# A change to a kernel

A Trainium2 kernel in raw Bass. Each change is traced through the code before it is run; then its result is given, and at the end why.

## The inputs

From the reference program:

~~~python
kernel_name = 'mk_seq_postln_d2_jaxref_r8_9c2f17'
~~~

The reference program's inputs, by name, type and shape:

~~~text
L0_attn_hidden_states: float32 [4, 512, 256]
L0_attn_Wq: float32 [2048, 256]
L0_attn_bq: float32 [2048]
L0_attn_Wk: float32 [512, 256]
L0_attn_bk: float32 [512]
L0_attn_Wv: float32 [512, 256]
L0_attn_bv: float32 [512]
L0_attn_Wo: float32 [256, 2048]
L0_ffn_select_weight: float32 [8, 256, 8]
L0_ffn_select_mean_diff: float32 [8, 256]
L0_ffn_imp_center: float32 [8]
L0_ffn_imp_slope: float32 [8]
L0_ffn_lora_update: float32 [8, 256, 8]
L0_ffn_lora_degen: float32 [8, 256, 8]
L0_ffn_bias_w: float32 [8, 256]
L0_ffn_debias_w: float32 [8, 256]
L1_attn_Wq: float32 [256, 256]
L1_attn_Wk: float32 [256, 256]
L1_attn_Wv: float32 [256, 256]
L1_attn_Wo: float32 [256, 256]
L1_attn_bo: float32 [256]
L1_ffn_G: float32 [256, 8]
L1_ffn_gate_w: float32 [8, 32, 256]
L1_ffn_up_w: float32 [8, 32, 256]
L1_ffn_down_w: float32 [8, 256, 32]
L1_ffn_lora_A: float32 [8, 16, 256]
L1_ffn_lora_B: float32 [8, 256, 16]
~~~

## The kernel

This version passes the check below. Parts that the changes do not touch are left out, as marked.

~~~python
from contextlib import ExitStack
import concourse.bass as bass
from concourse import mybir
F32 = mybir.dt.float32
F32R = mybir.dt.float32r
ALU = mybir.AluOpType
ACT = mybir.ActivationFunctionType
AX = mybir.AxisListType
P = 128
B, T, D = 4, 512, 256
KD = D // P
NT = T // P
# ... lines 13 to 26 left out
H1, DH1 = 16, 16
# ... lines 28 to 50 left out
def at_least(eng, sem, value):
    if not isinstance(value, int) or value > 0:
        eng.wait_ge(sem, value)
# ... lines 54 to 57 left out
        self.eng, self.sem, self.base, self.n = eng, sem, each * b, 0
# ... lines 59 to 73 left out
def no_piece(stage, n):
# ... lines 75 to 77 left out
def layer0_attention(nc, a, kept, ctx):
    with ExitStack() as memory:
# ... lines 80 to 83 left out
        def sem(name):
            return ctx.enter_context(nc.semaphore(name))
# ... lines 86 to 101 left out
        stage = sq[:, 0:12, :].rearrange("p (s c) n -> p s (c n)", s=3)
# ... lines 103 to 114 left out
        wo_in, x_in, xT_in = sem("wo_in"), sem("x_in"), sem("xT_in")
        stage_in = [sem(f"stage_in{s}") for s in range(3)]
        w_hi_ready, w_lo_ready = sem("w_hi_ready"), sem("w_lo_ready")
# ... lines 118 to 128 left out
        bc_done, scaled, s_hi_ready = sem("bc_done"), sem("scaled"), sem("s_hi_ready")
# ... lines 130 to 142 left out
        def sync(sp):
            sp.dma_start(stage[:, 0, :], a["wkvT0"]).then_inc(stage_in[0], 16)
# ... lines 145 to 148 left out
            for k in range(KD):
                sp.dma_start(stage[:, 1 + k, :], a["wqT0"][:, k]).then_inc(stage_in[1 + k], 16)
# ... lines 151 to 153 left out
            sp.dma_start(wo[:, :, :], a["woT0"]).then_inc(wo_in, 16)
# ... lines 155 to 171 left out
        def gpsimd(pool, beside):
# ... lines 173 to 187 left out
            def body(b, to_keep, beside=no_piece):
# ... lines 189 to 194 left out
                for n in range(1, H0, 2):
# ... lines 196 to 198 left out
                    beside("scaled", n)
# ... lines 200 to 204 left out
        def tensor(pe, beside):
# ... lines 206 to 232 left out
            def q_bank_free(b, kind, n):
                k = USE[kind, n]
                if k < 3:
                    at_least(pe, scaled, H0 * b)
                elif USES[k - 3][0] == "query":
                    pe.wait_ge(sq_ready, H0 * b + USES[k - 3][1] + 1)
                else:
                    pe.wait_ge(scaled, H0 * b + USES[k - 3][1] + 1)
# ... lines 241 to 275 left out
            def factor(b, n):
# ... lines 277 to 281 left out
                for q in range(HALVES):
                    mm = pe.matmul(q_bank("factor", n)[:, q * TH:(q + 1) * TH], pick[:, HALVES * h + q:HALVES * h + q + 1].broadcast_to([P, P]),
# ... lines 284 to 301 left out
            pe.wait_ge(w_lo_ready, 1)
            pe.wait_ge(w_hi_ready, 1)
            def body(b, first, beside=no_piece):
                pe.wait_ge(xT_hi_ready, KD * (b + 1))
                pe.wait_ge(xT_lo_ready, KD * (b + 1))
                for t in range(NT):
                    key_value(b, t)
                    beside("key", t)
                if first:
                    state(b)
                    pe.wait_ge(w_hi_ready, len(W_STAGES))
                    pe.wait_ge(w_lo_ready, len(W_STAGES))
# ... lines 314 to 318 left out
                pe.wait_ge(wo_in, 16)
# ... lines 320 to 352 left out
        def scalar(act, beside):
# ... lines 354 to 373 left out
            def scaled_hi(b, n):
                act.wait_ge(scaled, H0 * b + n + 1)
                at_least(act, y_done, H0 * b + max(0, n - 2))
                act.activation(s_hi[:, n % 3, :], sq[:, n, :], ACT.Copy).then_inc(s_hi_ready, 1)
            def split_weights(s):
                act.wait_ge(stage_in[s], 16)
                act.activation(w_parts(s)[0], stage[:, s, :], ACT.Copy).then_inc(w_hi_ready, 1)
# ... lines 381 to 386 left out
            def body(b, first, more, beside=no_piece):
                for t in range(NT):
# ... lines 389 to 395 left out
                    beside("key", t)
# ... lines 397 to 429 left out
        def vector(dve, beside):
# ... lines 431 to 438 left out
            def split_weights(s):
                dve.wait_ge(w_hi_ready, s + 1)
                hi, lo = w_parts(s)
                dve.tensor_tensor(lo, stage[:, s, :], hi.bitcast(F32), ALU.subtract).then_inc(w_lo_ready, 1)
            def key_value(b, last, beside):
                for t in range(NT):
# ... lines 445 to 458 left out
                    beside("key", t)
# ... lines 460 to 470 left out
            def scaled_lo(b, n):
                dve.wait_ge(s_hi_ready, H0 * b + n + 1)
                dve.wait_ge(scaled, H0 * b + n + 1)
                dve.tensor_tensor(s_lo[:, n % 3, :], sq[:, n, :], s_hi[:, n % 3, :].bitcast(F32), ALU.subtract).then_inc(s_lo_ready[0], 1)
            def scale(b, n):
                dve.wait_ge(bc_done, H0 * b + n + 1)
                dve.wait_ge(sq_ready, H0 * b + n + 1)
                dve.tensor_tensor(sq[:, n, :], sq[:, n, :], q_bank("factor", n)[:, :], ALU.mult).then_inc(scaled, 1)
# ... lines 479 to 505 left out
            def body(b, last, more, beside=no_piece):
# ... lines 507 to 520 left out
                for g in range(G0):
                    dst = ksel[:, g, :, :].rearrange("p j c -> p (j c)")
                    for r in range(2):
                        cp = dve.tensor_copy(dst[:, 16 * r:16 * r + (2 * HALVES - 1) * 33 + 1:33], bank_a[1][:, g:g + 1].broadcast_to([P, 2 * HALVES]))
# ... lines 525 to 573 left out
        first.y_done, first.q_done, first.scaled, first.v_ready, first.sk_ready, first.zk_ready = y_done, q_done, scaled, v_ready, sk_ready, zk_ready
# ... lines 575 to 579 left out
def over_last(x, n):
    return x.rearrange("p (a o) -> p a o", o=1).broadcast_to([x.shape[0], x.shape[1], n])
def over_tiles(x):
    return x.rearrange("p (o n) -> p o n", o=1).broadcast_to([P, NT, x.shape[1]])
def update_attention_experts(nc, a, kept, out, first):
    with ExitStack() as ctx:
        def sb(name, shape, dt=F32, parts=P):
            return ctx.enter_context(nc.sbuf_tensor(name, [parts] + shape, dt))
        def sem(name):
            return ctx.enter_context(nc.semaphore(name))
# ... lines 590 to 596 left out
        half, ones_row, ones_row_ready = kept.half, kept.ones_row, sem("ones_row_ready")
        rstd1, xf, ssq, pr, gt, gmax, kmax, keep = kept.rstd1, kept.xf, kept.ssq, kept.pr, kept.gt, kept.gmax, kept.kmax, kept.keep
# ... lines 599 to 601 left out
        v = sb("v1", [2, NT, H1, 32])
# ... lines 603 to 619 left out
        ln = {i: {"bn": sb(f"ln{i}_bn", [NT, 6]), "tmp": sb(f"ln{i}_tmp", [NT, 3]), "mean_neg": sb(f"ln{i}_mean_neg", [NT]), "shift": sb(f"ln{i}_shift", [NT]), "var": sb(f"ln{i}_var", [NT]),
                  "rstd": sb(f"ln{i}_rstd", [NT])} for i in (3, 4)}
        ln[2] = kept.ln2
        side = [ctx.enter_context(nc.psum_tensor(f"side{i}", [P, 512], F32)) for i in range(2)]
        side_k = [x[:, :].rearrange("p (k n) -> p k n", k=KD) for x in side]
        side_t = side_k
        bank_s = [ctx.enter_context(nc.psum_tensor(f"bank_s{i}", [P, 512], F32)) for i in range(2)]
        bank_st = [ctx.enter_context(nc.psum_tensor(f"bank_st{i}", [P, 512], F32)) for i in range(2)]
        bank_c = ctx.enter_context(nc.psum_tensor("bank_c", [P, 512], F32))
        bank_t = ctx.enter_context(nc.psum_tensor("bank_t", [P, 512], F32))
        banks = {0: side[0], 1: side[1], "n": bank_st[1]}
        def selection(b, i):
            return "n" if b == 0 else i
        def by_k(home):
            return banks[home][:, :].rearrange("p (k n) -> p k n", k=KD)
        last_banks = ((side[1], side[0]), (bank_s[0], bank_s[1]), (bank_st[0], bank_st[1]), (bank_c, bank_t))
        tile_banks = tuple(bank[:, 0:D] for bank in bank_s + bank_st)
        def half_tiles(i):
            return slice(2 * i, 2 * i + 2)
        def half_tokens(i):
            return slice(2 * P * i, 2 * P * (i + 1))
        wo_in, raw_in = sem("wo1_in"), kept.raw_in
        w_hi_ready, w_lo_ready = sem("w1_hi_ready"), sem("w1_lo_ready")
        half_ready, zeros_ready, v_ones_ready, k_ones_in = sem("half_ready"), sem("zeros_ready"), sem("v_ones_ready"), sem("k_ones_in")
        fprod_ready, fsum_done, fconst_ready = sem("fprod_ready"), sem("fsum_done"), sem("fconst_ready")
        rstd1_ready, x1_ready = sem("rstd1_ready"), sem("x1_ready")
        x1T_done, x1T_ready, ssq_ready = sem("x1T_done"), sem("x1T_ready"), sem("ssq_ready")
        pr_done, pr_ready, gate_step, zc_ready, ge_ready, gate_ready, hm_ready = (
            sem("pr_done"), sem("pr_ready"), sem("gate_step"), sem("zc_ready"), sem("ge_ready"), sem("gate_ready"), sem("hm_ready"))
        hmT_done, hmT_ready, up_done, r2_ready = sem("hmT_done"), sem("hmT_ready"), sem("up_done"), sem("r2_ready")
        bn_ready, merge_step, var_ready, rstd_ready, shift_ready, x_ready = (
            {i: sem(f"ln{i}_{n}_ready") for i in (2, 3, 4)} for n in ("bn", "merge", "var", "rstd", "shift", "x"))
        x2T_done, x2T_hi_ready, x2T_lo_ready, x2_kept = sem("x2T_done"), sem("x2T_hi_ready"), sem("x2T_lo_ready"), sem("x2_kept")
        qk_done, qk_hi_ready, qk_lo_ready = sem("qk_done"), sem("qk_hi_ready"), sem("qk_lo_ready")
        stack_in = [sem("stack_in0"), sem("stack_in1")]
        vp_done, v_ready = sem("vp_done"), sem("v1_ready")
        s_done, max_ready = sem("s_done"), sem("max_ready")
        nmax_hi_ready, nmax_lo_ready = sem("nmax_hi_ready"), sem("nmax_lo_ready")
        maxT_done, sh_ready, shift_in = sem("maxT_done"), sem("sh_ready"), sem("shift_in")
        st_done, p_ready, pv_done = sem("st_done"), sem("p_ready"), sem("pv_done")
        ct_ready, ctT_done, rsum_ready, cx_ready = sem("ct_ready"), sem("ctT_done"), sem("rsum_ready"), sem("cx_ready")
        wo_done, r3_ready = sem("wo_done"), sem("r3_ready")
        x3T_done, x3T_hi_ready, x3T_lo_ready = sem("x3T_done"), sem("x3T_hi_ready"), sem("x3T_lo_ready")
        up_in_done, gate_in_done = sem("up_in_done"), sem("gate_in_done")
        th_ready, uw_ready, sg_ready, hid_ready = sem("th_ready"), sem("uw_ready"), sem("sg_ready"), sem("hid_ready")
        lgT_done, lgT_ready, lg_done = sem("lgT_done"), sem("lgT_ready"), sem("lg_done")
        route_step, rel_ready, re_ready, w_ready = sem("route_step"), sem("rel_ready"), sem("re_ready"), sem("w_ready")
# ... lines 667 to 681 left out
        def _(sp):
            first.sync(sp)
            def load_stack(b, i):
                half_, keys = divmod(i, 2)
                stack = ks if keys else qs
                base = ROW_TILE * half_
                hi_rows, lo_row = ((0, DH1), 2 * DH1) if keys else ((0, 2 * DH1), DH1)
                def rows_out(src, row):
                    sp.dma_start(stack[base + row:base + row + DH1, b % 2, :, :].bitcast(F32),
                                 src[:, i % 2, :].bitcast(F32)).then_inc(stack_in[half_], 16)
                at_least(sp, st_done, 64 * (b - 1))
                sp.wait_ge(qk_hi_ready, 4 * b + i + 1)
                for row in hi_rows:
                    rows_out(qk_hi, row)
                sp.wait_ge(qk_lo_ready, 4 * b + i + 1)
                rows_out(qk_lo, lo_row)
            def shift(b, g):
                sp.wait_ge(sh_ready, 4 * b + g + 1)
                heads = slice(4 * (g % 2), 4 * (g % 2) + 4)
                for i in range(2):
                    row = ROW_TILE * (g // 2) + ROWS_S + i
                    sp.dma_start(qs[row:row + 1, b % 2, heads, :].bitcast(F32), sh[4 * i:4 * i + 4, :].bitcast(F32)).then_inc(shift_in, 16)
            def store(b):
                sp.wait_ge(x_ready[4], NT * (b + 1))
                sp.dma_start(out.rearrange("b (c p h) d -> b p c (h d)", p=P, h=2)[b],
                             xk[:, b % 2, :, :].rearrange("p (c h) d -> p c (h d)", h=2)).then_inc(stored[b % 2], 16)
            def body(b):
                shift(b, 1)
                if b + 1 < B:
                    load_stack(b + 1, 0)
                    load_stack(b + 1, 1)
                shift(b, 2)
                if b + 1 < B:
                    load_stack(b + 1, 2)
                    load_stack(b + 1, 3)
                shift(b, 3)
                if b > 1:
                    store(b - 2)
                if b + 1 < B:
                    shift(b + 1, 0)
            def key_ones(parity):
                for half_ in range(2):
                    row = ROW_TILE * half_ + ROWS_S
                    sp.dma_start(ks[row:row + 2, parity, :, :].rearrange("p h (c m) -> p (h c) m", m=P).bitcast(F32),
                                 ones_row[:, :].rearrange("p (o m) -> p o m", o=1).broadcast_to([2, H1 // 2 * NT, P]).bitcast(F32)).then_inc(k_ones_in, 16)
# ... lines 727 to 739 stand in the diff
            for c in range(2):
                sp.wait_ge(x_ready[4], NT * (B - 1) + 2 * (c + 1))
                sp.dma_start(out[B - 1, c * 2 * P:(c + 1) * 2 * P].rearrange("(p h) d -> p (h d)", h=2),
                             xk[:, (B - 1) % 2, 2 * c:2 * c + 2, :].rearrange("p h d -> p (h d)")).then_inc(stored[(B - 1) % 2], 16)
            sp.wait_ge(stored[0], 16 * (B // 2))
            sp.wait_ge(stored[1], 16 * (B // 2 + 1))
        @block.gpsimd
        def _(pool):
            def rstd_x1(first_b, last_b):
                part = slice(NT * first_b, NT * last_b)
                pool.wait_ge(half_ready, 1)
                pool.wait_ge(first.stats_ready, last_b)
                pool.tensor_tensor(rstd1[:, part].rearrange("p (t o) -> p t o", o=1), stats[:, part, 1:2],
                                   half[:, part].rearrange("p (t o) -> p t o", o=1), ALU.pow).then_inc(rstd1_ready, last_b - first_b)
            def normalize_first():
                pool.wait_ge(rstd1_ready, 1)
                pool.wait_ge(first.res_kept, 1)
                for t in range(NT):
                    pool.tensor_scalar(xf[:, t, :], tile(xs, 0, t), tile(stats, 0, t)[:, 0:1], rstd1[:, t:t + 1], ALU.add, ALU.mult).then_inc(x1_ready, 1)
            def split_weights(i, n0, n1, hi, lo):
                pool.wait_ge(w_hi_ready, i + 1)
                pool.tensor_tensor(lo[:, :, :].rearrange("p k n -> p (k n)"), raw[:, n0:n1],
                                   hi[:, :, :].rearrange("p k n -> p (k n)").bitcast(F32), ALU.subtract).then_inc(w_lo_ready, 1)
            def rstd(i, b):
# ... lines 764 to 766 left out
                pool.tensor_tensor(ln[i]["shift"][:, :], ln[i]["mean_neg"][:, :], ln[i]["rstd"][:, :], ALU.mult).then_inc(shift_ready[i], 1)
            def hidden_update(b):
                pool.wait_ge(gate_ready, b + 1)
                for t in range(NT):
                    pool.tensor_tensor(hm[:, t, 0:E0 * R0].rearrange("p (n r) -> p n r", r=R0),
                                       pr[:, t, E0 * S0:E0 * (S0 + R0)].rearrange("p (n r) -> p n r", r=R0),
                                       over_last(hm[:, t, E0 * R0:U0], R0), ALU.mult).then_inc(hm_ready, 1)
            def keep_x2(b):
                pool.wait_ge(x2T_done, 2 * (b + 1))
                pool.wait_ge(kept.update_in, 32)
                pool.tensor_tensor(tiles(xs, b), xf[:, :, :], over_tiles(bo[:, :]), ALU.add).then_inc(x2_kept, 1)
            def body(b):
# ... lines 779 to 781 left out
                    rstd_x1(2, 3)
                if b > 0:
                    rstd(3, b - 1)
                if b + 1 < B:
                    keep_x2(b + 1)
                if b > 1:
                    rstd(4, b - 2)
                if b + 2 < B:
                    hidden_update(b + 2)
                if b == 0:
                    rstd_x1(3, 4)
                if b + 1 == B:
                    rstd(4, b - 1)
            def beside(stage, n):
                if stage == "setup":
                    pool.memset(half[:, :], -0.5).then_inc(half_ready, 1)
                if stage == "start":
                    rstd_x1(0, 2)
                    normalize_first()
# ... lines 801 to 816 stand in the diff
            rstd(4, B - 1)
        @block.tensor
        def _(pe):
            last_read = {}
            def take(bank):
                if bank in last_read:
                    pe.wait_ge(*last_read[bank])
            def turn(src, done, ready, b, i, home):
                pe.wait_ge(ready, NT * b + 2 * i + 2)
                take(home)
                for t in range(2):
                    for k in range(KD):
                        mm = pe.transpose(by_k(home)[:, k, t * P:(t + 1) * P], src[:, 2 * i + t, k * P:(k + 1) * P], ident[:, :])
                mm.then_inc(done, 1)
            def turn_x1(b, i):
                turn(xf, x1T_done, x1_ready, b, i, selection(b, i))
                last_read[selection(b, i)] = (x1T_ready, 2 * b + i + 1)
            def select(b, i):
                pe.wait_ge(x1T_ready, 2 * b + i + 1)
# ... lines 836 to 839 left out
                        mm = pe.matmul(by_k(selection(b, i))[:, t, 0:W0], x1T[:, k, tok:tok + P], fw[:, k, :], start=k == 0, stop=k == KD - 1)
                mm.then_inc(pr_done, 1)
                last_read[selection(b, i)] = (pr_ready, 2 * b + i + 1)
            def turn_hm(b):
                pe.wait_ge(hm_ready, NT * (b + 1))
                take(0)
                for t in range(NT):
                    mm = pe.transpose(side[0][0:U0, t * P:(t + 1) * P], hm[:, t, :], ident[:, :])
                mm.then_inc(hmT_done, 1)
                last_read[0] = (hmT_ready, b + 1)
            def update(b, i):
                pe.wait_ge(hmT_ready, b + 1)
                take(i)
                for t in range(2):
                    tok = (2 * i + t) * P
                    mm = pe.matmul(side_t[i][:, t, :], hmT[:, tok:tok + P], down0[:, :], start=True, stop=True)
                mm.then_inc(up_done, 1)
                last_read[i] = (r2_ready, NT * b + 2 * i + 2)
            def turn_x2(b, i):
# ... lines 859 to 864 stand in the diff
                cols = slice(first, first + P)
                n = 0
                for k in range(KD):
                    for lhs, rhs in split_passes(wqkv_hi[:, k, cols], wqkv_lo[:, k, cols], x2T_hi[:, k, :], x2T_lo[:, k, :]):
                        mm = pe.matmul(side[i % 2][:, :], lhs, rhs, start=n == 0, stop=n == 3 * KD - 1)
                        n += 1
                mm.then_inc(qk_done, 1)
                last_read[i % 2] = (qk_lo_ready, 4 * b + i + 1)
            def value(b, i):
                pe.wait_ge(x2T_lo_ready, 2 * (b + 1))
                take(i)
                for t in range(2):
                    tok = slice((2 * i + t) * P, (2 * i + t + 1) * P)
                    n = 0
                    for k in range(KD):
                        for lhs, rhs in split_passes(x2T_hi[:, k, tok], x2T_lo[:, k, tok], wqkv_hi[:, k, 2 * D:], wqkv_lo[:, k, 2 * D:]):
                            mm = pe.matmul(side_t[i][:, t, :], lhs, rhs, start=n == 0, stop=n == 3 * KD - 1)
                            n += 1
                mm.then_inc(vp_done, 1)
                last_read[i] = (v_ready, 2 * b + i + 1)
            def heads_of(h, rows_):
                first = ROW_TILE * (h // (H1 // 2))
                return slice(first, first + rows_), h % (H1 // 2)
            def score(b, h, t):
                if h % 8 == 0 and t == 0:
                    pe.wait_ge(stack_in[h // 8], 16 * STACK_DMAS * (b + 1))
                u = 4 * h + t
                at_least(pe, max_ready, 64 * b + u - 1)
                part, slot = heads_of(h, ROWS_S)
                pe.matmul(bank_s[u % 2][:, :], qs[part, b % 2, slot, t * P:(t + 1) * P], ks[part, b % 2, slot, :],
                          start=True, stop=True).then_inc(s_done, 1)
            def turn_max(b, g):
                pe.wait_ge(nmax_lo_ready, 4 * b + g + 1)
                take("t")
                for t in range(NT):
                    mm = pe.transpose(bank_t[0:8, t * P:(t + 1) * P], nmax_parts[:, t, :].bitcast(F32), ident[:, :])
                mm.then_inc(maxT_done, 1)
# ... lines 902 to 907 stand in the diff
                at_least(pe, p_ready, 64 * b + u - 1)
                part, slot = heads_of(h, ROWS_ST)
                pe.matmul(bank_st[u % 2][:, :], ks[part, b % 2, slot, kt * P:(kt + 1) * P], qs[part, b % 2, slot, :],
                          start=True, stop=True).then_inc(st_done, 1)
            def context(b, s):
                g, kt = divmod(s, 4)
                if s == 0:
                    pe.wait_ge(v_ready, 2 * (b + 1))
                    pe.wait_ge(v_ones_ready, 1)
                if kt == 0:
                    at_least(pe, ct_ready, 4 * b + g)
                pe.wait_ge(p_ready, 64 * b + 4 * s + 4)
                for j in range(4):
                    mm = pe.matmul(bank_c[32 * j:32 * j + 32, :], v[:, b % 2, kt, 4 * g + j, :], probs[:, (4 * s + j) % SLOTS, :],
                                   start=kt == 0, stop=kt == 3)
                mm.then_inc(pv_done, 1)
            def turn_context(b, g):
                pe.wait_ge(ct_ready, 4 * b + g + 1)
                take("t")
                for t in range(NT):
                    mm = pe.transpose(bank_t[:, t * P:(t + 1) * P], ctT[:, t * P:(t + 1) * P], ident[:, :])
                mm.then_inc(ctT_done, 1)
# ... lines 930 to 935 stand in the diff
                        mm = pe.matmul(side_t[c][:, half_, :], cx[:, 2 * half_ + i, c * P:(c + 1) * P], wo[:, i, :], start=i == 0, stop=i == 1)
                mm.then_inc(wo_done, 1)
                last_read[c] = (r3_ready, 2 * b + c + 1)
            def out_project_last(b):
                pe.wait_ge(cx_ready, 4 * (b + 1))
                for t in range(NT):
                    c, half_ = divmod(t, 2)
                    for i in range(2):
                        mm = pe.matmul(tile_banks[t], cx[:, 2 * half_ + i, c * P:(c + 1) * P], wo[:, i, :], start=i == 0, stop=i == 1)
                    mm.then_inc(wo_done, 1)
            def turn_x3(b, i):
                turn(xk[:, b % 2], x3T_done, x_ready[3], b, i, i)
                last_read[i] = (x3T_lo_ready, 2 * b + i + 1)
            def route(b):
                pe.wait_ge(x3T_lo_ready, 2 * (b + 1))
                take("t")
                n = 0
                for k in range(KD):
                    for lhs, rhs in split_passes(win_hi[:, k, WA + WB:], win_lo[:, k, WA + WB:], x3T_hi[:, k, :], x3T_lo[:, k, :]):
# ... lines 955 to 1007 left out
            def body(b):
                more, most, back, back2 = b + 1 < B, b + 2 < B, b > 0, b > 1
                e = expert_half(b)
                for n in range(2 * SUBS):
# ... lines 1012 to 1024 left out
                    if n in (8, 9) and more:
                        query_key(b + 1, n - 8)
                    if n in (10, 11) and back:
                        turn_x3(b - 1, n - 10)
                    if n in (12, 13) and more:
                        value(b + 1, n - 12)
                    if n in (14, 15) and more:
                        query_key(b + 1, n - 12)
# ... lines 1033 to 1069 left out
            def beside(stage, n):
                if stage == "key":
# ... lines 1072 to 1076 left out
                        select(0, 0)
                if stage == "query":
                    if n == 0:
                        select(0, 1)
                    if n == 6:
                        take("n")
                    if n == 7:
                        last_read[0] = (first.m_lo_ready, maps + 1)
                        turn_hm(0)
                    if n == 8:
                        take(0)
                    if n == 10:
                        last_read[0] = (first.m_lo_ready, maps + 3)
                        pe.wait_ge(kept.update_in, 32)
                        update(0, 0)
                    if n == 13:
                        last_read[1] = (first.m_lo_ready, maps + 4)
                        update(0, 1)
                if stage == "project":
                    if n == 3:
# ... lines 1097 to 1133 stand in the diff
            turn_context(B - 1, 3)
            pe.wait_ge(ct_ready, 4 * B)
            out_project_last(B - 1)
            for i in range(2):
                turn_x3(B - 1, i)
            route(B - 1)
            turn_logits(B - 1)
            expert_gate(B - 1, 0)
            expert_up(B - 1, 0)
            for t in range(1, NT):
                if t == NT - 1:
                    pe.wait_ge(rel_ready, B)
                expert_part(B - 1, t, slice(WA, WA + WB), last_banks[t][1], up_in_done)
                expert_part(B - 1, t, slice(0, WA), last_banks[t][0], gate_in_done)
            for c in range(3):
                turn_hidden(B - 1, c)
            expert_out_last(B - 1)
        @block.scalar
        def _(act):
            def normalize(i, b, x, ts=range(NT)):
                act.wait_ge(shift_ready[i], b + 1)
                for t in ts:
                    act.activation(x[:, t, :], x[:, t, :], ACT.Identity, bias=ln[i]["shift"][:, t:t + 1],
                                   scale=ln[i]["rstd"][:, t:t + 1]).then_inc(x_ready[i], 1)
# ... lines 1158 to 1160 left out
            def squares(b, ts):
# ... lines 1162 to 1164 left out
                for t in ts:
                    act.activation(squared[:, t, :], xf[:, t, :], ACT.Square, accum_out=ssq[:, t:t + 1]).then_inc(ssq_ready, 1)
# ... lines 1167 to 1172 left out
            def x2T_out(b, i):
                act.wait_ge(x2T_done, 2 * b + i + 1)
                if b == 0:
                    act.wait_ge(first.kvT_done, B)
                    act.wait_ge(first.sk_sum_step, (NT - 1) * B)
                act.activation(x2T_hi[:, :, half_tokens(i)], side_k[i], ACT.Copy).then_inc(x2T_hi_ready, 1)
            def qk_out(b, i):
                act.wait_ge(qk_done, 4 * b + i + 1)
                at_least(act, stack_in[1 - i // 2], 16 * STACK_DMAS * (b + i // 2))
                act.activation(qk_hi[:, i % 2, :], side[i % 2][:, :], ACT.Copy).then_inc(qk_hi_ready, 1)
            def value_out(b, i):
                act.wait_ge(v_ones_ready, 1)
                at_least(act, pv_done, SUBS * (b - 1))
                act.wait_ge(vp_done, 2 * b + i + 1)
                act.activation(v[:, b % 2, half_tiles(i), :, 0:DH1], side[i][:, :].rearrange("p (t h d) -> p t h d", t=2, d=DH1),
                               ACT.Copy).then_inc(v_ready, 1)
# ... lines 1189 to 1219 left out
            def body(b):
                more, most, back, back2 = b + 1 < B, b + 2 < B, b > 0, b > 1
                e = expert_half(b)
                for n in range(2 * SUBS):
# ... lines 1224 to 1228 left out
                    if n == 5 and more:
                        normalize(2, b + 1, xf)
                    if n in (6, 7) and more:
                        x2T_out(b + 1, n - 6)
                    if n in (8, 9) and more:
                        qk_out(b + 1, n - 8)
                    if n in (8, 16, 24):
                        context_out(b, n // 8 - 1)
                    if n == 9 and back:
                        normalize(3, b - 1, xk[:, (b - 1) % 2])
# ... lines 1239 to 1242 left out
                    if n in (12, 13) and more:
                        value_out(b + 1, n - 12)
                    if n == 13 and back:
                        lgT_out(b - 1)
                    if n in (14, 15) and more:
                        qk_out(b + 1, n - 12)
# ... lines 1249 to 1254 left out
                    if n in (20, 21) and back2:
                        normalize(4, b - 2, xk[:, b % 2], (0, 1) if n == 20 else (2, 3))
# ... lines 1257 to 1266 left out
                    if n == 31 and not more:
                        normalize(4, b - 1, xk[:, (b - 1) % 2])
            def split_weights(i, n0, n1, hi):
                act.wait_ge(raw_in[i], 16)
                act.activation(hi[:, :, :].rearrange("p k n -> p (k n)"), raw[:, n0:n1], ACT.Copy).then_inc(w_hi_ready, 1)
            def beside(stage, n):
                if stage == "key":
                    if n == 0:
                        act.wait_ge(kept.consts_in, 16 * len(kept.consts))
                        act.wait_ge(first.xT_lo_ready, KD * B)
                        act.activation(ones_row[:, :], ones[0:2, :], ACT.Copy).then_inc(ones_row_ready, 1)
                    if n in (1, 2):
                        x1T_out(0, n - 1)
                    if n == 2:
                        squares(0, range(NT))
                if stage == "state":
                    act.wait_ge(first.sk_ready, NT * B)
                    act.wait_ge(first.v_ready, NT * B)
                    split_weights(0, 0, RAW_SPLIT, wqkv_hi)
                if stage == "query":
                    if n == 3:
                        gate_exp(0)
# ... lines 1289 to 1313 stand in the diff
            for b in range(B):
                body(b)
            context_out(B - 1, 3)
            normalize(3, B - 1, xk[:, (B - 1) % 2])
            for i in range(2):
                x3T_out(B - 1, i)
            lgT_out(B - 1)
            route_exp(B - 1)
            for t in range(NT):
                tanh(B - 1, t, last_banks[t][0])
            for c in range(3):
                hidden_out(B - 1, c)
            normalize(4, B - 1, xk[:, (B - 1) % 2])
        @block.vector
        def _(dve):
            def normalize_x1(b, ts=range(NT)):
                dve.wait_ge(rstd1_ready, b + 1)
                at_least(dve, x2_kept, b)
                for t in ts:
                    dve.tensor_scalar(xf[:, t, :], tile(xs, b, t), tile(stats, b, t)[:, 0:1],
                                      rstd1[:, NT * b + t:NT * b + t + 1], ALU.add, ALU.mult).then_inc(x1_ready, 1)
            def first_max(step, values, key, eq, mask, top, ktop):
                step(dve.tensor_reduce(top[:, :], values, AX.X, ALU.max))
                step(dve.tensor_tensor(eq[:, :, :], values, over_last(top[:, :], E0), ALU.is_equal))
                step(dve.tensor_tensor(key[:, :, :], eq[:, :, :], over_tiles(rank[:, :]), ALU.mult))
                step(dve.tensor_reduce(ktop[:, :], key[:, :, :], AX.X, ALU.max))
                step(dve.tensor_tensor(mask[:, :, :], key[:, :, :], over_last(ktop[:, :], E0), ALU.is_equal))
            GATE_STEPS = (6, 8)
            def projections(b, i):
                dve.wait_ge(pr_done, 2 * b + i + 1)
                dve.tensor_tensor(pr[:, half_tiles(i), :], by_k(selection(b, i))[:, :, 0:W0],
                                  fconst[:, :].rearrange("p (o n) -> p o n", o=1).broadcast_to([P, 2, W0]), ALU.subtract).then_inc(pr_ready, 1)
# ... lines 1346 to 1358 left out
            def gate_pick(b):
                step = Steps(dve, gate_step, sum(GATE_STEPS), b)
                step.n = GATE_STEPS[0]
                dve.wait_ge(ge_ready, b + 1)
                step(dve.tensor_scalar(gt["e1"][:, :, :], gt["e"][:, :, :], 1.0, None, ALU.add))
                step(dve.reciprocal(gt["gate"][:, :, :], gt["e1"][:, :, :]))
                first_max(step, gt["gate"][:, :, :], gt["key"], gt["eq"], gt["pick"], gmax, kmax)
                step(dve.tensor_scalar(keep[:, :], gmax[:, :], -1.0, 2.0, ALU.mult, ALU.add))
                dve.tensor_tensor(hm[:, :, E0 * R0:U0], gt["pick"][:, :, :], over_last(gmax[:, :], E0), ALU.mult).then_inc(gate_ready, 1)
# ... lines 1368 to 1374 left out
            def update_stats(b, ts):
                for t in ts:
                    dve.wait_ge(r2_ready, NT * b + t + 1)
                    tile_stats(2, xf, (t,))
# ... lines 1379 to 1384 left out
            def add_update(b, i):
                dve.wait_ge(up_done, 2 * b + i + 1)
                for t in (2 * i, 2 * i + 1):
                    dve.scalar_tensor_tensor(out=xf[:, t, :], in0=xf[:, t, :], scalar=keep[:, t:t + 1], in1=side_t[i][:, t % 2, :],
                                             op0=ALU.mult, op1=ALU.add).then_inc(r2_ready, 1)
            def x2T_rest(b, i):
                dve.wait_ge(x2T_hi_ready, 2 * b + i + 1)
                dve.tensor_tensor(x2T_lo[:, :, half_tokens(i)], side_k[i], x2T_hi[:, :, half_tokens(i)].bitcast(F32),
                                  ALU.subtract).then_inc(x2T_lo_ready, 1)
            def qk_rest(b, i):
                dve.wait_ge(qk_hi_ready, 4 * b + i + 1)
                dve.tensor_tensor(qk_lo[:, i % 2, :], side[i % 2][:, :], qk_hi[:, i % 2, :].bitcast(F32), ALU.subtract).then_inc(qk_lo_ready, 1)
# ... lines 1397 to 1478 left out
            def body(b):
                more, most, back, back2 = b + 1 < B, b + 2 < B, b > 0, b > 1
                e = expert_half(b)
                for n in range(2 * SUBS):
# ... lines 1483 to 1491 left out
                    if n in (3, 4) and more:
                        update_stats(b + 1, (0, 1) if n == 3 else (2, 3))
# ... lines 1494 to 1503 left out
                    if n == 7 and more:
                        x2T_rest(b + 1, 0)
                        x2T_rest(b + 1, 1)
                    if n == 8 and back:
                        merge(3, b - 1)
                    if n in (9, 10) and more:
                        qk_rest(b + 1, n - 9)
# ... lines 1511 to 1522 left out
                    if n in (15, 16) and more:
                        qk_rest(b + 1, n - 13)
# ... lines 1525 to 1540 left out
                    if n == 23 and most:
                        gate_pick(b + 2)
                    if n == 25 and more:
                        split_maxima(b + 1, 0)
                    if n in (29, 30) and not more:
                        add_experts(b - 1, n - 29)
                    if n == 31 and not more:
                        expert_stats(b - 1, 0)
                        expert_stats(b - 1, 1)
                        merge(4, b - 1)
            def constant_products():
                dve.wait_ge(kept.consts_in, 16 * len(kept.consts))
                dve.wait_ge(first.xT_lo_ready, KD * B)
                for k in range(KD):
                    sel = fw[:, k, 0:E0 * (S0 + R0)].rearrange("p (m n s) -> p m n s", m=2, s=S0)
                    dst = fprod[:, k, 0:E0 * (S0 + R0)].rearrange("p (m n s) -> p m n s", m=2, s=S0)
                    for m in range(2):
                        pd = dve.tensor_tensor(dst[:, m], sel[:, m], over_last(md[:, k, m * E0:(m + 1) * E0], S0), ALU.mult)
                    pd.then_inc(fprod_ready, 1)
                dve.scalar_tensor_tensor(out=fprod[:, :, W0 - E0:W0], in0=md[:, :, 0:E0], scalar=0.5, in1=md[:, :, 0:E0],
                                         op0=ALU.mult, op1=ALU.mult).then_inc(fprod_ready, 1)
# ... lines 1562 to 1568 stand in the diff
                if stage == "keys":
                    projections(0, 0)
                if stage == "query":
                    if n == 1:
                        projections(0, 1)
                    if n == 2:
                        gate_scores(0)
                    if n == 3:
                        gate_pick(0)
                    if n == 11:
                        add_update(0, 0)
# ... lines 1580 to 1606 stand in the diff
                body(b)
            context_out(B - 1, 3)
            last = xk[:, (B - 1) % 2]
            def add_tile(t, done, base, other, ready):
                dve.wait_ge(done, base + t + 1)
                dve.tensor_tensor(last[:, t, :], tile_banks[t], other, ALU.add).then_inc(ready, 1)
            def tile_stats_last(i, t, ready, base):
                dve.wait_ge(ready, base + t + 1)
                tile_stats(i, last, (t,))
            at_least(dve, stored[(B - 1) % 2], 16 * ((B - 1) // 2))
            for t in range(NT):
                add_tile(t, wo_done, 2 * (B - 1), tile(xs, B - 1, t), r3_ready)
                if t:
                    tile_stats_last(3, t - 1, r3_ready, 2 * (B - 1))
            tile_stats_last(3, NT - 1, r3_ready, 2 * (B - 1))
            merge(3, B - 1)
            for i in range(2):
                x3T_rest(B - 1, i)
            route_rel(B - 1)
            route_first(B - 1)
# ... lines 1627 to 1636 left out
class Kept:
    CONSTS = (("ident", [P]), ("ones_pp", [P]), ("fw", [KD, W0]), ("md", [KD, 2 * E0]), ("slope", [E0]), ("center", [E0]), ("rank", [E0]))
    def __init__(self, nc, ctx):
# ... lines 1640 to 1657 left out
        self.ones_row, self.spare = sb("ones_row", [P], F32R, parts=2), sb("spare", [112])
# ... lines 1659 to 1662 left out
        self.qs, self.ks = sb("qs", [2, H1 // 2, T], F32R), sb("ks", [2, H1 // 2, T], F32R)
# ... lines 1664 to 1667 left out
        self.xf, self.x1T, self.ssq = sb("xf", [NT, D]), sb("x1T", [KD, T]), sb("ssq", [NT])
        self.pr, self.hm = sb("pr", [NT, W0]), sb("hm", [NT, U0])
        self.gt = {n: sb(f"gt_{n}", [NT, E0]) for n in (
            "score", "dist", "rdist", "rel", "cent", "z", "zc", "e", "e1", "gate", "eq", "key", "pick")}
        self.gmax, self.kmax, self.keep = sb("gmax", [NT]), sb("kmax", [NT]), sb("keep", [NT])
        self.bn0, self.bn0_tmp = sb("bn0", [NT, 6]), sb("bn0_tmp", [NT, 3])
        self.ln2 = {"bn": sb("ln2_bn", [NT, 6]), "tmp": sb("ln2_tmp", [NT, 3]), "mean_neg": sb("ln2_mean_neg", [NT]),
                    "shift": sb("ln2_shift", [NT]), "var": sb("ln2_var", [NT]), "rstd": sb("ln2_rstd", [NT])}
# ... lines 1676 to 1682 left out
def constants():
# ... lines 1684 to 1692 left out
    return {"pick": pick, "part_c": part_c, "part_m": part_m, "ones": np.ones((P, 1), np.float32),
            "ident": np.eye(P, dtype=np.float32), "ones_pp": np.ones((P, P), np.float32),
            "rank": np.broadcast_to(np.arange(E0, 0, -1).astype(np.float32), (P, E0))}
def laid_out(i):
# ... lines 1697 to 1699 left out
    def by_place(w):
        return w.reshape(D, 2, H1 // 2, DH1).swapaxes(2, 3).reshape(D, D)
    i = {k: np.asarray(v) for k, v in i.items()}
    x = i["L0_attn_hidden_states"]
    arrays = {
# ... lines 1705 to 1710 left out
        "bk": np.broadcast_to(i["L0_attn_bk"], (P, 512)),
        "bv": np.broadcast_to(i["L0_attn_bv"], (P, 512)),
# ... lines 1713 to 1716 left out
        "slope": np.broadcast_to(i["L0_ffn_imp_slope"], (P, E0)),
        "center": np.broadcast_to(i["L0_ffn_imp_center"], (P, E0)),
# ... lines 1719 to 1721 left out
        "bo": np.broadcast_to(i["L1_attn_bo"], (P, D)),
# ... lines 1723 to 1740 left out
~~~

## The check

Each version is built for the chip and then run in the instruction-level simulator with its race detector on. The run must end, and the outputs must be finite and agree with the reference within bounds. A version can fail by a data race, a semaphore race, a deadlock, NaN or inf, wrong values, a read of memory that it has not written, or a refusal by the build. The simulator fills memory that was never written with NaN and refuses most reads of bytes that still belong to an earlier tile.

## Change 1, to the kernel above

~~~diff
--- before.py
+++ after.py
@@ -727,13 +727,13 @@
             sp.wait_ge(ones_row_ready, 1)
             sp.wait_ge(first.q_done, H0 * B)
             key_ones(0)
+            for i in range(4):
+                load_stack(0, i)
+            shift(0, 0)
             sp.wait_ge(first.y_done, H0 * B)
             sp.dma_start(wo[:, :, :], a["wo1"]).then_inc(wo_in, 16)
             sp.dma_start(down1[:, :, :], a["down1"]).then_inc(down1_in, 16)
             key_ones(1)
-            for i in range(4):
-                load_stack(0, i)
-            shift(0, 0)
             for b in range(B):
                 body(b)
             store(B - 2)
@@ -801,16 +801,16 @@
                 if stage == "keys summed":
                     hidden_update(0)
                     split_weights(0, 0, RAW_SPLIT, wqkv_hi, wqkv_lo)
-                if stage == "scaled" and n == 9:
+                if stage == "scaled" and n == 7:
                     rstd(2, 0)
             first.gpsimd(pool, beside)
+            keep_x2(0)
             pool.wait_ge(first.y_done, H0 * B)
             pool.memset(v[:, :, :, :, :], 0.0).then_inc(zeros_ready, 1)
-            keep_x2(0)
             pool.wait_ge(zeros_ready, 1)
             pool.memset(v[:, :, :, :, DH1:DH1 + 1], 1.0).then_inc(v_ones_ready, 1)
+            hidden_update(1)
             split_weights(1, RAW_SPLIT, RAW_END, win_hi, win_lo)
-            hidden_update(1)
             for b in range(B):
                 body(b)
             rstd(3, B - 1)
@@ -859,6 +859,7 @@
                 turn(xf, x2T_done, x_ready[2], b, i, i)
                 last_read[i] = (x2T_lo_ready, 2 * b + i + 1)
             def query_key(b, i):
+                pe.wait_ge(w_lo_ready, 1)
                 pe.wait_ge(x2T_lo_ready, 2 * (b + 1))
                 take(i % 2)
                 first = (i % 2) * D + (i // 2) * P
@@ -902,6 +903,8 @@
                 last_read["t"] = (sh_ready, 4 * b + g + 1)
             def turned_score(b, s, j):
                 g, kt = divmod(s, 4)
+                if b == 1 and s == 0 and j == 0:
+                    pe.wait_ge(k_ones_in, 64)
                 if kt == 0 and j == 0:
                     pe.wait_ge(shift_in, 32 * (4 * b + g + 1))
                 h, u = 4 * g + j, 4 * s + j
@@ -930,6 +933,7 @@
                 last_read["t"] = (cx_ready, 4 * b + g + 1)
             def out_project(b, c):
                 pe.wait_ge(cx_ready, 4 * (b + 1))
+                pe.wait_ge(wo_in, 16)
                 take(c)
                 for half_ in range(2):
                     for i in range(2):
@@ -1097,37 +1101,36 @@
                         take(0)
                     if n == 5:
                         take(1)
-                    if n == 11:
+                    if n == 10:
                         last_read[0] = (first.m_lo_ready, maps + 7)
                         turn_x2(0, 0)
-                    if n == 13:
+                    if n == 12:
                         last_read[1] = (first.m_lo_ready, maps + 8)
                         turn_x2(0, 1)
+                    if n == 14:
+                        query_key(0, 0)
             first.tensor(pe, beside)
-            pe.wait_ge(w_lo_ready, 1)
-            for i in range(2):
-                query_key(0, i)
+            query_key(0, 1)
             for i in range(2):
                 turn_x1(1, i)
             for i in range(2):
                 select(1, i)
+            for i in range(2):
+                value(0, i)
+            for i in (2, 3):
+                query_key(0, i)
             pe.wait_ge(first.scaled, H0 * B)
             last_read["t"] = (first.res_ready, B)
             for h in range(FIRST_LEAD):
                 for t in range(NT):
                     score(0, h, t)
-                if h in (0, 1):
-                    query_key(0, 2 + h)
-                if h in (2, 3):
-                    value(0, h - 2)
                 if h == 4:
                     turn_max(0, 0)
                 if h == 5:
                     turn_hm(1)
-            pe.wait_ge(k_ones_in, 64)
+            pe.wait_ge(k_ones_in, 32)
             pe.wait_ge(first.den_ready, 2 * B)
             pe.wait_ge(first.res_ready, B)
-            pe.wait_ge(wo_in, 16)
             for b in range(B):
                 body(b)
             context(B - 1, SUBS - 1)
@@ -1289,25 +1292,23 @@
                     if n == 7:
                         hmT_out(0)
                 if stage == "project":
-                    if n == 10:
-                        normalize(2, 0, xf, (0, 1))
-                    if n == 11:
-                        normalize(2, 0, xf, (2, 3))
-                    if n in (13, 15):
-                        x2T_out(0, (n - 13) // 2)
+                    if n in (9, 10):
+                        normalize(2, 0, xf, (0, 1) if n == 9 else (2, 3))
+                    if n in (12, 14):
+                        x2T_out(0, (n - 12) // 2)
             first.scalar(act, beside)
             for i in range(2):
                 qk_out(0, i)
             for i in range(2):
                 x1T_out(1, i)
             squares(1, range(NT))
+            for i in range(2):
+                value_out(0, i)
             gate_exp(1)
+            for i in (2, 3):
+                qk_out(0, i)
             act.wait_ge(first.y_done, H0 * B)
             split_weights(1, RAW_SPLIT, RAW_END, win_hi)
-            for i in (2, 3):
-                qk_out(0, i)
-            for i in range(2):
-                value_out(0, i)
             shift_out(0, 0)
             hmT_out(1)
             act.wait_ge(w_lo_ready, 2)
@@ -1562,7 +1563,7 @@
             def beside(stage, n):
                 if stage == "start":
                     constant_products()
-                if stage == "key" and n == 1:
+                if stage == "key" and n == 0:
                     dve.wait_ge(fsum_done, 1)
                     dve.tensor_copy(fconst[:, :], banks["n"][:, 0:W0]).then_inc(fconst_ready, 1)
                     dve.wait_ge(fconst_ready, 1)
@@ -1580,27 +1581,25 @@
                 if stage == "project":
                     if n == 5:
                         add_update(0, 1)
-                    if n in (6, 7):
-                        update_stats(0, (0, 1) if n == 6 else (2, 3))
-                    if n == 8:
+                    if n == 6:
+                        update_stats(0, range(NT))
+                    if n == 7:
                         merge(2, 0)
-                    if n == 14:
-                        x2T_rest(0, 0)
+                    if n in (13, 15):
+                        x2T_rest(0, (n - 13) // 2)
             residual, residual_stats, residual_merge = first.vector(dve, beside)
-            x2T_rest(0, 1)
-            for i in range(2):
-                qk_rest(0, i)
+            qk_rest(0, 0)
             normalize_x1(1)
+            qk_rest(0, 1)
             residual(B - 1)
             for i in range(2):
                 projections(1, i)
             gate_scores(1)
+            gate_pick(1)
             for h in range(FIRST_LEAD):
                 maxima(0, h, range(NT))
                 if h in (0, 1):
                     qk_rest(0, 2 + h)
-                if h == 1:
-                    gate_pick(1)
                 if h == 3:
                     split_maxima(0, 0)
             for b in range(B):
~~~

### Trace

1. Hunks in diff order.
 - sync: `load_stack(0, 0..3)` and `shift(0, 0)` move ahead of the `first.y_done` wait, the `wo`/`down1` loads and `key_ones(1)`. Touches `qs`, `ks` parity 0, `stack_in`, `shift_in`, `wo_in`, `k_ones_in`.
 - gpsimd: `rstd(2, 0)` at scaled n=7; `keep_x2(0)` before the `y_done` wait; `hidden_update(1)` before `split_weights(1, ...)`.
 - tensor `query_key`: adds `w_lo_ready` >= 1.
 - tensor `turned_score`: adds `k_ones_in` >= 64 at b=1, s=0, j=0.
 - tensor `out_project`: adds `wo_in` >= 16.
 - tensor prologue: `turn_x2` at project n=10, 12; `query_key(0, 0)` at n=14; `value(0, i)` and `query_key(0, 2..3)` before the scores; pre-body `k_ones_in` wait 64 -> 32; `wo_in` wait dropped.
 - scalar: `normalize(2)` at 9, 10; `x2T_out` at 12, 14; `value_out` and `qk_out(0, 2..3)` before `y_done`.
 - vector: fconst copy at key n=0; stats at 6, merge at 7, `x2T_rest` at 13, 15; `normalize_x1(1)` between the two `qk_rest`; `gate_pick(1)` before the lead loop.

2. sync order. `key_ones(0)` issues two DMAs, each `.then_inc(k_ones_in, 16)`. Next come the four stacks, `shift(0, 0)`, the `y_done` wait, two weight loads, then `key_ones(1)` with two more DMAs on the same semaphore. Does moving the stacks close a cycle? `load_stack(0, 0)` needs `qk_hi_ready` 1 and `qk_lo_ready` 1, from `qk_out(0, 0)` and `qk_rest(0, 0)`, the first entries after `first.scalar` and `first.vector`. `load_stack(0, 3)` needs `qk_lo_ready` 4, from `qk_rest(0, 3)` at vector h=1, after `maxima(0, 1)`. Those scores need `stack_in[0]` only, filled by stacks 0 and 1. No cycle here.

3. Is `qs`/`ks` parity 0 free before `y_done`? `key_ones(0)` already writes `ks` parity 0 after `q_done`. What layer 0 overlays on `qs` lies in left-out lines (86-101, 1659-1667), so this stays undecided.

4. gpsimd. `keep_x2(0)` waits `x2T_done` 2, given by `turn_x2(0, 1)` inside `first.tensor`, and does not depend on anything later in Pool's stream. `hidden_update(1)` waits `gate_ready` 2, from `gate_pick(1)`, which needs `ge_ready` 2 from `gate_exp(1)` on scalar. Scalar runs `value_out(0, 0..1)` before that, needing `v_ones_ready`, which Pool gives before `hidden_update(1)`. The order closes.

5. Side banks. PE order: `query_key(0,0)` side0, `query_key(0,1)` side1, `turn_x1(1,0)` takes side0 at `qk_lo_ready` 1, `turn_x1(1,1)` takes side1 at 2. Vector gives 1, then `normalize_x1(1)` (needs `x2_kept` 1), then 2. `select(1, i)` take at `x1T_ready` 3 and 4. `value(0, i)` take at `pr_ready` 3 and 4, from `projections(1, i)`. `query_key(0, 2)` takes side0 at `v_ready` 1; `query_key(0, 3)` takes side1 at `v_ready` 2. `turn_hm(1)` takes side0 at `qk_lo_ready` 3. Each take names the last reader, so the banks hold.

6. Scalar `qk_out(0, 2)` overwrites `qk_hi[:, 0]` after `at_least(act, stack_in[0], 16 * STACK_DMAS * 1)`, meaning stacks 0 and 1 landed. sync now issues them before `y_done`, so the wait can be met. `qk_rest(0, 2)` waits `qk_hi_ready` 3, which comes after that wait, so `qk_lo[:, 0]` is also free.

7. `query_key(0, 0)` at PE project n=14 waits `x2T_lo_ready` 2, given by `x2T_rest(0, 1)` at vector project n=15. Could vector need PE work after n=14 to get there? `scale(b, 15)` needs `bc_done` 16; how far PE's factors run ahead of the project stage is in left-out lines 314-352, and the vector loop is in 507-573. Undecided; no cycle is shown. `w_lo_ready` 1 comes from Pool's "keys summed" call, ahead of this.

8. `wo_in` and `k_ones_in`. `wo_in` has one DMA and a full count of 16, waited for at each `out_project`; `out_project_last` follows earlier projections on the same engine. `wo` is covered. The new early stats and merge steps only shift positions in the same order: stats 6, merge 7, normalize 9.

9. `k_ones_in` has four DMAs: 64 in total. The old wait of 64 required all four. The new pre-body `pe.wait_ge(k_ones_in, 32)` means to cover the two of `key_ones(0)`, read by `turned_score` at b=0 through `ks[part, 0, ...]` with ROWS_ST rows. Can increments of `key_ones(1)` help reach 32? sync issues it after `sh_ready` 1, `y_done` 64-style full count and two non-blocking DMA starts. `sh_ready` 1 comes from `shift_out(0, 0)`, which follows `turn_max(0, 0)` at PE h=4. PE's 32 wait comes after h=5 and onward, so `key_ones(1)` may issue before PE reaches that wait.

10. Correction to one number in step 9: the `y_done` threshold is `H0 * B`; its value does not matter. Is `key_ones(0)` known complete before `key_ones(1)` issues by another route? sync never waits on `k_ones_in`. Scores wait only for `stack_in`, and stack DMAs do not increment `k_ones_in`. The Trainium skill's DMA page states that DMAs from one issuing engine do not complete in order, and that increments from two in-flight DMAs sharing a semaphore can fill a wait before the first has landed. It asks for the full count or separate semaphores. So 32 may be made of part of `key_ones(0)` and part of `key_ones(1)`, and no wait on `k_ones_in` orders them.

11. Does a later wait repair it? The 64 wait fires only at b=1, s=0, j=0. For b=0 `turned_score` waits only `shift_in` 32, whose DMAs write `qs`, not `ks`. Neither wait changes which increments can meet the ambiguous 32. The wait is met by different increments on different schedules, whatever timing the simulator uses.

12. Other shared counts: `stack_in[0]` at `16 * STACK_DMAS` covers stacks 0 and 1. The next ones on it are `load_stack(1, 0)`, issued after `shift(0, 1)` and needing `qk_hi_ready` 5, from body work on scalar. That PE work comes after the first-batch scores that wait for `stack_in`, so the count is not mixed.

13. Weighing: the unordered `k_ones_in` >= 32 follows from printed lines on every schedule as a semaphore ambiguity. The `qs` overlay and the n=14 / n=15 order are only possible faults on unseen lines. A detector of semaphore races should report the 32 wait first. The forecast is a semaphore race.

Verdict before the run: it fails with a semaphore race (chance of passing: 13 in 100).

### Result

The version failed with a semaphore race.

~~~text
SemaphoreRace: PE (I-2468) waits for semaphore $160 k_ones_in >= 32, which can be met by SP (I-99) (incremented it to 16), SP (I-100) (incremented it to 32) and also by SP (I-127) (incremented it to 48), SP (I-128) (incremented it to 64): on hardware the wait may pass after either.
~~~

## Trying a fix

Steps 9 and 10 found it: I-99 and I-100 are `key_ones(0)`, I-127 and I-128 `key_ones(1)`, and I-2468 is the lowered wait for 32. Ordering the second pair after the first pair's 32 keeps the early stacks and adds no semaphore.

~~~diff
--- before.py
+++ after.py
@@ -734,4 +734,5 @@
             sp.dma_start(wo[:, :, :], a["wo1"]).then_inc(wo_in, 16)
             sp.dma_start(down1[:, :, :], a["down1"]).then_inc(down1_in, 16)
+            sp.wait_ge(k_ones_in, 32)
             key_ones(1)
             for b in range(B):
~~~

Only the two earlier DMAs can meet the new wait, so increments 48 and 64 follow those that PE counts, and PE's 32 becomes unambiguous. Both DMAs are already issued when `sp` waits, so no cycle arises; the wait for 64 still covers all four. The remaining risk is a second fault behind this one, such as a data race on storage that left-out lines may overlay on `qs`; a pass seems likelier. Chance of passing: 83 in 100.

The patched version passed the check.

The run confirms that the added `sp.wait_ge(k_ones_in, 32)` removes the ambiguity and that no second fault hid behind it under this check; the patched version was not run on a chip. It cures the fault. The DMAs of `key_ones(1)`, and whatever `sp` issues after them, cannot start before those of `key_ones(0)` have landed. No part of the change is undone.

## Why change 1 failed

The Trainium skill's page on DMA gives the deciding rule: increments of two DMAs in flight on one semaphore can fill a count before the earlier data has landed. A later increment is harmless to a wait that does not count it when it is ordered after that wait, or after the increments that the wait counted. Before the change PE waited for the sum of all four, which no subset can reach. The lowered wait was not run on a chip.

The trace in hindsight. The forecast was right, and steps 9 to 11 decided it. Three uses of "only" overstate: `score` also waits for `max_ready` (steps 2 and 10), and `turned_score` also waits for `p_ready` (step 11). Neither wait covers `k_ones_in`, so the forecast of a semaphore race stands. Two counts hold for one case alone: `bc_done` 16 in step 7 for b=0, since `scale` waits for `H0 * b + n + 1`, and `shift_in` 32 in step 11 for g=0, since `turned_score` waits for `32 * (4 * b + g + 1)`. Nothing turns on either. Step 12 rests its "That PE work comes after the first-batch scores" partly on left-out body lines. For `stack_in[0]` printed lines suffice: scalar's `qk_out(0, 2)` waits for its full first count before the body gives `qk_hi_ready` 5. Steps 3 and 7 left the `qs`/`ks` overlay and the n=14 / n=15 order undecided. The patched version keeps both arrangements, so neither fails the check. Whether layer 0 overlays anything there rests on left-out lines, and no chip was tried.

To carry over. When a wait asks for only part of a semaphore's increments, as after a change that lowers it from the total, check that each increment it does not count is ordered after that wait or after the increments it counts; otherwise add that order or give the groups separate semaphores.
